# A change to a kernel

A Trainium2 kernel in raw Bass. Each change is traced through the code before it is run; then its result is given, and at the end why.

## The inputs

From the reference program:

~~~python
kernel_name = 'mk_metaformer_d1_conv_nchw256_0f2dba'
_drawn_inputs = setup_inputs
def setup_inputs(seed: int = 0):
    np.random.seed(seed)
    _w = jnp.asarray
    def _rec_inputs():
        import jax
        import jax.numpy as jnp
        _gk = jax.random.key(seed)
        x = -0.0009896 + 1 * jax.random.normal(jax.random.fold_in(_gk, 1), (2, 256, 56, 56), jnp.float32)
        return x
    x = _rec_inputs()
    def _L0_conv_setup():
        import jax, jax.numpy as jnp
        import numpy as np
        K = 7
        NH = 8
        def _window_start(L, k):
            i = jnp.arange(L)
            return jnp.clip(i - k // 2, 0, L - k)
        key = jax.random.key(seed)
        ks = jax.random.split(key, 5)
        B, C, H, W = (2, 256, 56, 56)
        return {'x': jax.random.normal(ks[0], (B, C, H, W), dtype=jnp.float32), 'w_qkv': jax.random.normal(ks[1], (3 * C, C), dtype=jnp.float32) * 0.02, 'b_qkv': jnp.zeros((3 * C,), dtype=jnp.float32), 'rpb': jax.random.normal(ks[2], (NH, 2 * K - 1, 2 * K - 1), dtype=jnp.float32) * 0.02, 'w_proj': jax.random.normal(ks[3], (C, C), dtype=jnp.float32) * 0.02, 'b_proj': jnp.zeros((C,), dtype=jnp.float32)}
    _L0_conv_all = _L0_conv_setup()
    _L0_conv_in = {k: v for k, v in _L0_conv_all.items() if k in ('w_qkv', 'b_qkv', 'rpb', 'w_proj', 'b_proj', )}
    del _L0_conv_all
    def _L0_ffn_setup():
        import jax, jax.numpy as jnp
        import numpy as np
        TOP_K = 2
        key = jax.random.key(seed)
        ks = jax.random.split(key, 4)
        B, L, D, H, E = (8, 4096, 256, 1024, 8)
        s = 0.02
        return {'x': jax.random.normal(ks[0], (B, L, D), jnp.float32), 'Wg': jax.random.normal(ks[1], (D, E), jnp.float32) * s, 'bg': jnp.zeros((E,), jnp.float32), 'W1': jax.random.normal(ks[2], (E, D, H), jnp.float32) * s, 'b1': jnp.zeros((E, H), jnp.float32), 'W2': jax.random.normal(ks[3], (E, H, D), jnp.float32) * s, 'b2': jnp.zeros((E, D), jnp.float32)}
    _L0_ffn_all = _L0_ffn_setup()
    _L0_ffn_in = {k: v for k, v in _L0_ffn_all.items() if k in ('Wg', 'bg', 'W1', 'b1', 'W2', 'b2', )}
    del _L0_ffn_all
    return {
        "x": x,
        "L0_conv_w_qkv": _L0_conv_in["w_qkv"],
        "L0_conv_b_qkv": _L0_conv_in["b_qkv"],
        "L0_conv_rpb": _L0_conv_in["rpb"],
        "L0_conv_w_proj": _L0_conv_in["w_proj"],
        "L0_conv_b_proj": _L0_conv_in["b_proj"],
        "L0_ffn_Wg": _L0_ffn_in["Wg"],
        "L0_ffn_bg": _L0_ffn_in["bg"],
        "L0_ffn_W1": _L0_ffn_in["W1"],
        "L0_ffn_b1": _L0_ffn_in["b1"],
        "L0_ffn_W2": _L0_ffn_in["W2"],
        "L0_ffn_b2": _L0_ffn_in["b2"],
    }
def setup_inputs(seed=0):
    import zlib
    import numpy as np
    out = dict(_drawn_inputs(seed))
    spreads = {'L0_conv_b_qkv': (0.0, 0.1),
     'L0_conv_b_proj': (0.0, 0.1),
     'L0_ffn_bg': (0.0, 0.1),
     'L0_ffn_b1': (0.0, 0.307),
     'L0_ffn_b2': (0.0, 0.1)}
    factors = {'L0_conv_w_qkv': 3.096, 'L0_conv_rpb': 28.237}
    for name, (base, spread) in spreads.items():
        noise = np.random.default_rng([zlib.crc32(name.encode()), seed]).standard_normal(out[name].shape)
        drawn = base * np.exp(spread * noise) if base else spread * noise
        out[name] = jnp.asarray(drawn.astype(out[name].dtype))
    for name, factor in factors.items():
        out[name] = (out[name] * factor).astype(out[name].dtype)
    return out
~~~

## The kernel

This version passes the check below. Parts that the changes do not touch are left out, as marked.

~~~python
import math
import concourse.bass as bass
from concourse import mybir
from contextlib import ExitStack
F32 = mybir.dt.float32
F16 = mybir.dt.float16
BF16 = mybir.dt.bfloat16
I32 = mybir.dt.int32
U32 = mybir.dt.uint32
ALU = mybir.AluOpType
ACT = mybir.ActivationFunctionType
AX = mybir.AxisListType
B, C, H, W = 2, 256, 56, 56
# ... lines 14 to 19 left out
QT = 112
# ... lines 21 to 29 left out
TPG = BAND // QT
# ... lines 31 to 41 left out
CHOICES = 2 * TOKENS
HT = ST // 2
NT = ((CHOICES + E * (HT - 1)) // HT + 1) // 2
PAIRS = E // 2
PAIR0 = NT - PAIRS - 3
# ... lines 47 to 49 left out
TAIL = C
ROW = TAIL + 1 + 2 * E
# ... lines 52 to 63 left out
    def sb(name, shape, dt):
        return c.enter_context(nc.sbuf_tensor("h_" + name, shape, dt))
# ... lines 66 to 108 left out
def stage_a(nc, x, wqkv, bqk, brow, rpb, w1, ident, rpb_pad, rpb_cols, qk_hi, qk_lo, v_rows, bias, w1s, ht, q_mask, k_mask,
            ident16, bproj, op):
    with ExitStack() as c:
        def sb(name, shape, dt):
            return c.enter_context(nc.sbuf_tensor(name, shape, dt))
# ... lines 114 to 125 left out
        xg = sb("a_x", [QT, 2, TPG, C], F32)
# ... lines 127 to 179 left out
        with nc.Block() as block:
            @block.sync
            def _(sp):
                def load(s, tok):
                    sp.dma_start(xg[:, s], x[bass.ds(tok, BAND), :].rearrange("(t p) c -> p t c", p=QT)
# ... lines 185 to 188 left out
                def step(s, tok, e, more):
# ... lines 190 to 192 left out
                    if e is not None:
# ... lines 194 to 232 left out
            def _(dve):
# ... lines 234 to 238 left out
                def normalise(s):
                    dve.wait_ge(x_in[s], 16)
                    dve.sem_inc(x_in[s], -16)
                    for t in range(TPG):
                        last = dve.bn_stats(st6[:, s, t, :], xg[:, s, t, :])
# ... lines 244 to 248 left out
                def scale(s):
# ... lines 250 to 254 left out
                    for t in range(TPG):
                        last = dve.tensor_scalar(xn[:, s, t, :], xg[:, s, t, :], st2[:, s, t, 0:1], rs[:, s, t:t + 1],
# ... lines 257 to 343 left out
            def _(act):
# ... lines 345 to 361 left out
                def step(s, e, ahead, last):
# ... lines 363 to 376 left out
                    if e is not None:
# ... lines 378 to 384 left out
                    if e is not None:
# ... lines 386 to 491 left out
    def sb(name, shape, dt):
        return c.enter_context(nc.sbuf_tensor("p_" + name, shape, dt))
# ... lines 494 to 501 left out
def opening(nc, c):
    def sb(name, shape, dt):
        return c.enter_context(nc.sbuf_tensor("o_" + name, shape, dt, side="right"))
    def sem(name):
        return c.enter_context(nc.semaphore("o_" + name))
    return {
# ... lines 508 to 513 left out
        "tok": sb("tok", [128, TOKENS // 128], I32),
# ... lines 515 to 525 left out
def stage_b(nc, qk_hi, qk_lo, v_rows, bias, q_mask, k_mask, ident16, attn, x, wproj, wg, bg, ident, consts, tri,
            tok_no, tile_consts, op, ht):
    with ExitStack() as c:
        def sb(name, shape, dt):
            return c.enter_context(nc.sbuf_tensor(name, shape, dt))
# ... lines 531 to 579 left out
        def tile_of(j):
            return j // SPT if j is not None and j < STEPS and j % SPT == 0 else None
        with nc.Block() as block:
            @block.sync
            def _(sp):
# ... lines 585 to 591 left out
                def pair(r, r0, r_next, r0_next):
                    for s in range(2):
                        for t in range(COLS):
                            n = s * COLS + t
                            sp.wait_ge(v_free, n + 1)
                            if r_next is None and n == COLS:
# ... lines 598 to 602 left out
                            elif r_next is not None:
                                load_values(sp, ht, v_rows, 0, t, r0_next)
                            if r_next is not None and t == 1:
                                sp.wait_ge(qk_used, s + 1)
                                load_half(s, r_next, r0_next)
                    if r_next is not None:
# ... lines 609 to 636 left out
            def _(pe):
# ... lines 638 to 641 left out
                def scores(j, opens):
# ... lines 643 to 648 left out
                    for u in range(2):
                        hp = 2 * (j % SPT) + u
                        for rows, q, k in ((128, q_st1, k_st1), (96, q_st2, k_st2)):
                            mm = pe.matmul(ps_s[:, j % 4, u * KEYS:(u + 1) * KEYS],
# ... lines 653 to 655 left out
                                           start=q is q_st1, stop=q is q_st2)
# ... lines 657 to 686 left out
                def pair(first, last):
# ... lines 688 to 691 left out
                    for k in range(STEPS + (V_LAG if last else 0)):
                        tr, va = (earlier(k, lag, first) for lag in (T_LAG, V_LAG))
                        if tr is not None and tr < STEPS:
# ... lines 695 to 698 left out
                        if va is not None:
                            take(pt_ok)
                        if tr is not None and tr < STEPS:
                            transposes(tr)
                        if va is not None:
# ... lines 704 to 711 left out
            def _(dve):
# ... lines 713 to 724 left out
                def pair(off, first, last):
# ... lines 726 to 754 left out
                    for k in range(STEPS + (FREE_LAG + 1 if last else 0)):
# ... lines 756 to 758 left out
                        if n is not None:
# ... lines 760 to 763 left out
                        if n is not None:
                            invert(n)
                        if ca is not None and ca < STEPS and ca % 2:
                            cast(ca - 1)
                            cast(ca)
                        if n is not None:
# ... lines 770 to 778 left out
            def _(act):
# ... lines 780 to 789 left out
                def pair(r, r0, r0_next, first, last):
                    used = 0
                    for k in range(STEPS + (STORE_LAG + 2 if last else 0)):
# ... lines 793 to 795 left out
                        for h in range(2):
                            n = tile_of(earlier(k, STORE_LAG + h, first))
                            if n is not None and not (last and k >= STORE_LAG + h and n >= TP - SP_TILES):
# ... lines 799 to 809 left out
                        if ev is not None and ev < STEPS:
                            used += 1
                            act.wait_ge(t_ok, used)
                            act.copy(pt_sb[:, ev % 4, :, :].rearrange("p m q -> p (m q)").bitcast(I32),
                                     ps_p[0:CK, ev % 2, :].bitcast(I32)).then_inc(pt_ok, 1)
# ... lines 815 to 822 left out
            def _(pool):
                pool.memset(p16[:, :, 2 * K2:2 * K2 + 32], 0.0).then_inc(clear, 1)
                def pair(first, last):
                    used = 0
                    for k in range(STEPS + (CAST_LAG if last else 0)):
                        j = earlier(k, CAST_LAG, first)
                        if j is not None and j < STEPS and j % 2:
# ... lines 830 to 839 left out
def stage_c(nc, x, attn, w2, b1, b2, ident16, x1_out, slots_dram, spare, carry, w2s, keep, op):
    with ExitStack() as c:
        def sb(name, shape, dt):
            return c.enter_context(nc.sbuf_tensor(name, shape, dt))
# ... lines 844 to 849 left out
        xs = sb("c_xs", [128, XS_RING, GPS, ROW], I32)
# ... lines 851 to 861 left out
        slot = sb("c_slot", [128, XS_RING, 2 * GPS], I32)
# ... lines 863 to 869 left out
        past = sb("c_past", [1, NT, E], F32)
        move = sb("c_move", [1, NT, E], F32)
        start = sb("c_start", [1, NT], F32)
        pad_no = sb("c_pad_no", [1, E], I32)
        expert_f = sb("c_expert_f", [1, NT], F32)
# ... lines 875 to 884 left out
        tile_no = tc[0:1, E + 1:E + 1 + NT]
        full_at = tc[0:1, E + 1 + NT:E + 1 + NT + MAXT]
# ... lines 887 to 925 left out
        with nc.Block() as block:
# ... lines 927 to 1084 left out
            def _(pool):
                def send(i):
                    pool.wait_ge(lo_ok, i + 1)
                    pool.wait_ge(row_ok, i + 1)
                    s = i % XS_RING
                    for b in range(2 * groups(i)):
                        pool.indirect_dma_start(out=slots_dram, out_offset=bass.IndirectOffsetOnAxis(
                            ap=slot[:, s, b:b + 1], axis=0), in_=xs[:, s, b // 2, :], in_offset=None).then_inc(sent[s], 16)
                for i in range(STEPS_C):
                    send(i)
# ... lines 1095 to 1097 left out
            def _(dve):
# ... lines 1099 to 1129 left out
                def choose(i):
# ... lines 1131 to 1137 left out
                    lg, top = xs_f[:, r, 0:n, TAIL + 1:TAIL + 1 + E], xs_f[:, r, 0:n, TAIL + 1 + E:ROW]
# ... lines 1139 to 1152 left out
                def place(i):
# ... lines 1154 to 1157 left out
                    link(dve.tensor_copy(xs[:, r, 0:n // 2, TAIL], tok_sb[:, begin(i):begin(i + 1)]))
# ... lines 1159 to 1162 left out
                def low_half(i):
                    r, n = i % XS_RING, groups(i)
                    dve.wait_ge(hi_ok, i + 1)
                    dve.tensor_tensor(xs16[:, r, 0:n, C:2 * C], xn[:, i % 2, 0:n], xs16[:, r, 0:n, 0:C], ALU.subtract
                                      ).then_inc(lo_ok, 1)
                def low_w2(p):
                    dve.wait_ge(w2_hi, p + 1)
                    dve.scalar_tensor_tensor(w2_part(1, p), w_in[:, p % 2], WSCALE, w2_part(0, p), ALU.mult, ALU.subtract
                                             ).then_inc(w2_free, 1)
                def tables():
                    dve.wait_ge(pos_ok, STEPS_C)
                    dve.tensor_copy(pad_no[:, :], carry[0:1, :]).then_inc(pad_ok, 1)
                    dve.memset(ones[:, :], 1.0)
                    dve.memset(n_end[:, 0:1], 0.0)
                    link(dve.tensor_tensor(cnt[:, :], carry[0:1, :], at_expert[:, 0:E], ALU.subtract))
                    link(dve.tensor_tensor(fill[:, :, :], cnt[:, :].rearrange("p (e a) -> p e a", a=1
                                                                              ).to_broadcast([1, E, MAXT]),
                                           full_at.rearrange("p (a n) -> p a n", a=1).to_broadcast([1, E, MAXT]), ALU.is_gt))
                    link(dve.tensor_reduce(n_t[:, :], fill[:, :, :], AX.X, ALU.add))
                    link(dve.tensor_tensor_scan(n_end[:, 1:E + 1], ones[:, :], n_t[:, :], 0.0, ALU.mult, ALU.add))
                    link(dve.scalar_tensor_tensor(first[:, :], n_end[:, :], -float(ST), at_expert, ALU.mult, ALU.add))
                    link(dve.tensor_tensor(past[:, :, :], tile_no.rearrange("p (t a) -> p t a", a=1).to_broadcast([1, NT, E]),
                                           n_end[:, 1:E + 1].rearrange("p (a e) -> p a e", a=1).to_broadcast([1, NT, E]),
                                           ALU.is_ge))
                    link(dve.tensor_reduce(expert_f[:, :], past[:, :, 0:E - 1], AX.X, ALU.add))
                    dve.tensor_copy(keep["tile_expert"][:, :], expert_f[:, :])
                    link(dve.tensor_tensor(jump[:, :], first[:, 1:E + 1], first[:, 0:E], ALU.subtract))
                    link(dve.tensor_tensor(move[:, :, :], past[:, :, :], jump[:, :].rearrange("p (a e) -> p a e", a=1
                                                                                            ).to_broadcast([1, NT, E]),
                                           ALU.mult))
                    link(dve.tensor_reduce(start[:, :], move[:, :, :], AX.X, ALU.add))
                    link(dve.scalar_tensor_tensor(keep["row_no"][:, :], tile_no, float(ST), start[:, :], ALU.mult, ALU.add))
                dve.memset(hot[:, :, :, :].rearrange("p s b e -> p (s b e)").bitcast(F32), 0.0).then_inc(ready, 1)
                for i in range(STEPS_C + 1):
                    if i < STEPS_C:
                        residual(i)
                        scales(i)
                    if i:
                        choose(i - 1)
                        low_half(i - 1)
                        place(i - 1)
                    if i < STEPS_C:
                        for p in parts[i]:
                            low_w2(p)
                tables()
def tables():
    import numpy as np
    p = np.arange(128)[:, None]
    route = [np.arange(E)[None] + 0 * p, CAP * np.arange(E)[None] + 0 * p]
    order = np.concatenate([np.arange(PAIR0), np.arange(NT - PAIRS, NT), np.arange(PAIR0, NT - PAIRS)])
    tiles = [CAP * np.arange(E + 1), order, ST * np.arange(MAXT) + HT, E - np.arange(E), HT * (np.arange(E) % 2)]
    tri = np.zeros((128, 2, 128), np.float32)
    tri[:, 0, :] = p < np.arange(128)[None]
    tri[:, 1, :] = 1
    spare = np.zeros((ST, ROW), np.int32)
    spare[:, TAIL] = TOKENS + np.arange(ST)
    tok_no = 128 * np.arange(TOKENS // 128)[None] + p
    return (np.concatenate(route, 1).astype(np.float32), np.concatenate(tiles)[None].astype(np.float32), tri,
            spare, tok_no.astype(np.int32))
C_CONSTS = 2 * E
T_CONSTS = E + 1 + NT + MAXT + 2 * E
def stage_e(nc, slots_dram, out, w1s, w2s, keep, tc, cf):
    with ExitStack() as c:
        def sb(name, shape, dt):
            return c.enter_context(nc.sbuf_tensor(name, shape, dt))
        def sem(name):
            return c.enter_context(nc.semaphore(name))
        U = 4
        LOOPED = NT // U * U - 2 * U
        assert LOOPED + 2 <= PAIR0
        halves = range(PAIR0, PAIR0 + PAIRS)
        id_e, b1_sb, b2_sb = keep["id"], keep["b1"], keep["b2"]
        tile_expert, row_no = keep["tile_expert"], keep["row_no"]
        xg = sb("e_xg", [128, U, 2, ROW], I32)
        xt = sb("e_xt", [128, 2, 2, 4, 128], F16)
        gf = sb("e_gf", [128, 4, ST], F32)
        g_hi = sb("e_g_hi", [128, 2, HC, ST], F16)
        g_lo = sb("e_g_lo", [128, 2, HC, ST], F16)
        y_f = sb("e_y_f", [128, 2, 2, C], F32)
        euler = sb("e_euler", [128, 2], F32)
# ... lines 1243 to 1248 stand in the diff
        some = sb("e_some", [1, E], F32)
        count = sb("e_count", [1, E], F32)
        ones = sb("e_ones", [1, E], F32)
        begins = sb("e_begins", [1, E], F32)
        pick = sb("e_pick", [1, E, E], F32)
        pick_no = sb("e_pick_no", [1, 2, E, E], F32)
        half_no = sb("e_half_no", [1, 2, E], F32)
        taken = sb("e_taken", [1, E], F32)
        full_no = sb("e_full_no", [1, 2, E], F32)
        half_expert = sb("e_half_expert", [1, E], I32)
        half_row = sb("e_half_row", [1, E], I32)
        ps_x = c.enter_context(nc.psum_tensor("e_ps_x", [128, 2 * 4 * 128], F16))
        ps_h = c.enter_context(nc.psum_tensor("e_ps_h", [128, 4, 512], F32))
        ps_y = c.enter_context(nc.psum_tensor("e_ps_y", [128, 2, 512], F32))
        xg16 = xg[:, :, :, :].bitcast(F16)
        xg_f = xg[:, :, :, :].bitcast(F32)
        def result(ends, s, h):
            return ps_h[:, h, 0:C] if ends else ps_y[:, s, h * C:(h + 1) * C]
        xg_in = [sem(f"e_xg_in{i}") for i in range(U)]
        xg_free = sem("e_xg_free")
        x_tr = sem("e_x_tr")
        xt_ok = sem("e_xt_ok")
        h_ok = sem("e_h_ok")
        g_ok = sem("e_g_ok")
        gs_ok = sem("e_gs_ok")
        y_ok = sem("e_y_ok")
        yf_ok = sem("e_yf_ok")
        y_out = sem("e_y_out")
        y_free = sem("e_y_free")
        y_done = sem("e_y_done")
        gap_ok = sem("e_gap_ok")
        sum_ok = sem("e_sum_ok")
        pow_ok = sem("e_pow_ok")
        gate_ok = sem("e_gate_ok")
        table_step = sem("e_table_step")
        halves_ok = sem("e_halves_ok")
        with nc.Block() as block:
            @block.sync
            def _(sp):
                def load(j, n):
                    row = sp.value_load(row_no[0:1, bass.ds(n, 1)], min_val=0, max_val=ROWS - ST)
                    sp.dma_start(xg[:, j], slots_dram[bass.ds(row, ST), :].rearrange("(h p) c -> p h c", p=128)
                                 ).then_inc(xg_in[j], 16)
                for j in range(U):
                    load(j, j)
                with sp.Fori(0, LOOPED // U - 1) as i:
                    for j in range(U):
                        sp.wait_ge(xg_free, 1)
                        sp.sem_inc(xg_free, -1)
                        load(j, U * (i + 1) + j)
                sp.wait_ge(halves_ok, 2)
                for n in range(LOOPED, NT):
                    sp.wait_ge(xg_free, 1)
                    sp.sem_inc(xg_free, -1)
                    if n not in halves:
                        load(n % U, n)
                        continue
                    for h in range(2):
                        u = 2 * (n - PAIR0) + h
                        row = sp.value_load(half_row[0:1, u:u + 1], min_val=0, max_val=ROWS - HT)
                        sp.dma_start(xg[:, n % U, h], slots_dram[bass.ds(row, HT), :]).then_inc(xg_in[n % U], 16)
            @block.gpsimd
            def _(pool):
                def weigh(j):
# ... lines 1313 to 1318 stand in the diff
                    pool.wait_ge(pow_ok, 1)
                    pool.sem_inc(pow_ok, -1)
                    pool.tensor_scalar(ex[:, :], ex[:, :], 1.0, None, ALU.add).then_inc(sum_ok, 1)
                    pool.wait_ge(sum_ok, 1)
                    pool.sem_inc(sum_ok, -1)
# ... lines 1324 to 1335 stand in the diff
                    pool.wait_ge(yf_ok, 1)
                    pool.sem_inc(yf_ok, -1)
                    for h in range(2):
                        last = pool.tensor_scalar(y_sb[:, s, h, :], y_f[:, s, h, :], gate[:, j, h:h + 1], None, ALU.mult)
# ... lines 1340 to 1345 stand in the diff
                            pool.wait_ge(y_done, 32 * n + 16)
                        scatter(j, h)
                def send_by_halves(j, n):
                    for h in range(2):
                        pool.wait_ge(yf_ok, h + 1)
                        pool.tensor_scalar(y_sb[:, j % 2, h, :], y_f[:, j % 2, h, :], gate[:, j, h:h + 1], None, ALU.mult
                                           ).then_inc(y_out, 1)
                        pool.wait_ge(y_out, h + 1)
                        if h == 0:
                            pool.wait_ge(y_done, 32 * n)
                        scatter(j, h)
                pool.memset(euler[:, :], math.e)
                pool.memset(invert[:, :], -1.0).then_inc(gate_ok, 1)
                pool.wait_ge(gate_ok, 1)
                pool.sem_inc(gate_ok, -1)
# ... lines 1361 to 1378 stand in the diff
                        send(n % U, n, n in halves)
                    else:
                        send_by_halves(n % U, n)
                pool.wait_ge(y_done, 32 * NT)
            @block.tensor
            def _(pe):
                def turn(m):
                    landed = 32 if m in halves else 16
                    pe.wait_ge(xg_in[m % U], landed)
                    pe.sem_inc(xg_in[m % U], -landed)
                    for h in range(2):
                        for q in range(4):
                            last = pe.transpose(ps_x[:, (4 * h + q) * 128:(4 * h + q + 1) * 128],
                                                xg16[:, m % U, h, q * 128:(q + 1) * 128], id_e[:, :])
                    last.then_inc(x_tr, 1)
                def up(m, e, first):
                    s = m % 2
                    pe.wait_ge(xt_ok, 1)
                    pe.sem_inc(xt_ok, -1)
                    for hc in range(HC):
                        if not first or hc >= 4:
                            pe.wait_ge(gs_ok, hc - 3 + (0 if first else HC))
                        n = 0
                        for k in range(KC):
                            for w, p in ((0, 0), (0, 1), (1, 0)):
                                a = k * FH + hc * 128
                                mm = pe.matmul(ps_h[:, hc % 4, 0:ST],
                                               w1s[:, bass.ds(e, 1), w, a:a + 128].rearrange("p a n -> p (a n)"),
                                               xt[:, s, :, 2 * p + k, :], start=n == 0, stop=n == 3 * KC - 1)
                                n += 1
                        mm.then_inc(h_ok, 1)
                    if not first:
                        pe.sem_inc(gs_ok, -HC)
                def down(m, s, experts, first=0, last=6 * HC):
                    for i in range(first, last):
                        h, n = i // (3 * HC), i % (3 * HC)
                        hc, (g, w) = n // 3, ((g_hi, 0), (g_hi, 1), (g_lo, 0))[n % 3]
                        a = hc * C
                        mm = pe.matmul(result(m == NT - 1, s, h), g[:, s, hc, h * 128:(h + 1) * 128],
                                       w2s[:, bass.ds(experts[h], 1), w, a:a + C].rearrange("p a n -> p (a n)"),
                                       start=n == 0, stop=n == 3 * HC - 1)
                        if n == 3 * HC - 1 and (h or m == NT - 1):
                            mm.then_inc(y_ok, 1)
                def up_halves(m, experts, now):
                    s = m % 2
                    pe.wait_ge(xt_ok, 1)
                    pe.sem_inc(xt_ok, -1)
                    pe.wait_ge(gs_ok, HC)
                    for hc in range(HC):
                        if hc >= 4:
                            pe.wait_ge(gs_ok, hc - 3 + HC)
                        for h, e in enumerate(experts):
                            n = 0
                            for k in range(KC):
                                for w, p in ((0, 0), (0, 1), (1, 0)):
                                    a = k * FH + hc * 128
                                    mm = pe.matmul(ps_h[:, hc % 4, h * HT:(h + 1) * HT],
                                                   w1s[:, bass.ds(e, 1), w, a:a + 128].rearrange("p a n -> p (a n)"),
                                                   xt[:, s, h, 2 * p + k, :], start=n == 0, stop=n == 3 * KC - 1)
                                    n += 1
                        mm.then_inc(h_ok, 1)
                        down(m - 1, (m - 1) % 2, now, 6 * hc, 6 * hc + 6)
                        if hc == 3:
                            turn(m + 1)
                    pe.sem_inc(gs_ok, -HC)
                def expert(n):
                    return pe.value_load(tile_expert[0:1, bass.ds(n, 1)], min_val=0, max_val=E - 1)
                def expert_of_half(u):
                    return pe.value_load(half_expert[0:1, u:u + 1], min_val=0, max_val=E - 1)
                turn(0)
                up(0, expert(0), True)
                turn(1)
                with pe.Fori(0, LOOPED // U) as i:
                    e = expert(U * i)
                    for j in range(U):
                        after = expert(U * i + j + 1)
                        up(j + 1, after, False)
                        turn(j + 2)
                        down(None, j % 2, (e, e))
                        e = after
# ... lines 1459 to 1461 left out
                for n in range(LOOPED, NT):
                    if n + 1 == NT:
# ... lines 1464 to 1470 left out
                    else:
                        e = expert(n + 1)
                        up(n + 1, e, False)
                        if n + 2 < NT:
# ... lines 1475 to 1478 left out
            def _(act):
                for n in range(NT):
# ... lines 1481 to 1502 left out
            def _(dve):
# ... lines 1504 to 1510 left out
                def half_tables():
                    at_expert = tc[0:1, 0:E]
                    k = E + 1 + NT + MAXT
# ... lines 1514 to 1537 left out
                def take_x(m, n, apart=False):
                    j, s = m % U, m % 2
# ... lines 1540 to 1547 left out
                    dve.tensor_copy(xt[:, s].rearrange("p h q n -> p (h q n)").bitcast(I32), ps_x[:, :].bitcast(I32)
                                    ).then_inc(xt_ok, 1)
                    for h in range(2):
                        last = dve.tensor_scalar(gap[:, j, h, :], xg_f[:, j, h, TAIL + 1 + E:TAIL + 3 + E],
                                                 xg_f[:, j, h, bass.ds(experts[h] + (TAIL + 1), 1)], 80.0, ALU.subtract, ALU.min)
# ... lines 1553 to 1594 left out
                for j in range(U):
# ... lines 1596 to 1598 left out
                with dve.Fori(1, LOOPED // U) as i:
                    for j in range(U):
                        split(1 - j % 2)
                        take_x(j + 2, U * i + j + 2)
                        take_y(j, U * i + j, False)
                dve.wait_ge(halves_ok, 2)
                for n in range(LOOPED, NT):
                    if n + 1 in halves:
                        split((n + 1) % 2, 0, 4)
                        take_x((n + 2) % U, n + 2, n + 2 in halves)
                        split((n + 1) % 2, 4, HC)
                    elif n + 1 < NT:
                        split((n + 1) % 2)
                        if n + 2 < NT:
                            take_x((n + 2) % U, n + 2, n + 2 in halves)
                    if n + 1 < NT:
                        take_y(n % U, n, False, n in halves)
# ... lines 1616 to 1637 left out
def program(nc, t, out):
# ... lines 1639 to 1646 left out
    slots = scratch("slots", [ROWS, ROW], I32)
    with ExitStack() as c:
# ... lines 1649 to 1660 left out
        keep = {n: c.enter_context(nc.sbuf_tensor(f"keep_{n}", shape, dt)) for n, shape, dt in (
            ("id", [128, 128], F16), ("b1", [128, E * HC], F32), ("b2", [128, E, C], F32),
            ("tile_expert", [1, NT], I32), ("row_no", [1, NT], I32), ("n_t", [1, E], F32), ("cnt", [1, E], F32))}
# ... lines 1664 to 1709 left out
~~~

## The check

Each version is built for the chip and then run in the instruction-level simulator with its race detector on. The run must end, and the outputs must be finite and agree with the reference within bounds. A version can fail by a data race, a semaphore race, a deadlock, NaN or inf, wrong values, a read of memory that it has not written, or a refusal by the build. The simulator fills memory that was never written with NaN and refuses most reads of bytes that still belong to an earlier tile.

## Change 1, to the kernel above

~~~diff
--- before.py
+++ after.py
@@ -1243,6 +1243,7 @@
         invert = sb("e_invert", [128, 2], F32)
         gap = sb("e_gap", [128, U, 2, 2], F32)
         ex = sb("e_ex", [128, 2], F32)
+        token = sb("e_token", [128, U, 2], I32)
         gate = sb("e_gate", [128, U, 2], F32)
         y_sb = sb("e_y", [128, 2, 2, C], F32)
         rest = sb("e_rest", [1, E], F32)
@@ -1313,6 +1314,7 @@
                     pool.wait_ge(gap_ok, 1)
                     pool.sem_inc(gap_ok, -1)
                     pool.tensor_tensor(ex[:, :], gap[:, j, :, 0], gap[:, j, :, 1], ALU.add).then_inc(sum_ok, 1)
+                    pool.tensor_copy(token[:, j, :], xg[:, j, :, TAIL]).then_inc(xg_free, 1)
                     pool.wait_ge(sum_ok, 1)
                     pool.sem_inc(sum_ok, -1)
                     pool.tensor_tensor(ex[:, :], euler[:, :], ex[:, :], ALU.pow).then_inc(pow_ok, 1)
@@ -1324,12 +1326,9 @@
                     pool.tensor_tensor(gate[:, j, :], ex[:, :], invert[:, :], ALU.pow).then_inc(gate_ok, 1)
                     pool.wait_ge(gate_ok, 1)
                     pool.sem_inc(gate_ok, -1)
-                def landed(n):
-                    pool.wait_ge(y_done, 32 * n)
-                    pool.sem_inc(xg_free, 1)
                 def scatter(j, h):
                     pool.indirect_dma_start(out=out, out_offset=bass.IndirectOffsetOnAxis(
-                        ap=xg[:, j, h, TAIL:TAIL + 1], axis=0), in_=y_sb[:, j % 2, h, :], in_offset=None,
+                        ap=token[:, j, h:h + 1], axis=0), in_=y_sb[:, j % 2, h, :], in_offset=None,
                         compute_op=ALU.add).then_inc(y_done, 16)
                 def send(j, n, apart=False):
                     s = j % 2
@@ -1340,6 +1339,8 @@
                     last.then_inc(y_out, 1)
                     pool.wait_ge(y_out, 1)
                     pool.sem_inc(y_out, -1)
+                    if n is not None:
+                        pool.wait_ge(y_done, 32 * n)
                     pool.sem_inc(y_free, 1)
                     for h in range(2):
                         if h and apart:
@@ -1361,18 +1362,13 @@
                 weigh(0)
                 weigh(1)
                 for j in range(U):
-                    if j:
-                        landed(j)
                     weigh((j + 2) % U)
-                    send(j, j)
+                    send(j, j if j else None)
                 with pool.Fori(1, LOOPED // U) as i:
                     for j in range(U):
-                        landed(U * i + j)
                         weigh((j + 2) % U)
                         send(j, U * i + j)
                 for n in range(LOOPED, NT):
-                    if n + 1 < NT:
-                        landed(n)
                     if n + 2 < NT:
                         weigh((n + 2) % U)
                     if n + 1 < NT:
~~~

### Trace

1. Hunks in order.
 - `token = sb("e_token", [128, U, 2], I32)`: new SBUF buffer, 32 bytes per partition, four slots.
 - `weigh`: a Pool copy of `xg[:, j, :, TAIL]` into `token[:, j, :]`, incrementing `xg_free`.
 - `landed` removed: it held a `y_done` wait at 32n and a sequencer `xg_free` increment.
 - `scatter`: offsets come from `token[:, j, h:h + 1]` instead of `xg`.
 - `send`: `wait_ge(y_done, 32 * n)` after the `y_out` wait, before the `y_free` increment.
 - Driver: the three `landed` calls go; the first `send` gets `None`.

2. Legality of the copy. Input `xg[:, j, :, TAIL]` is [128, 2], I32, step ROW = 256 + 1 + 16 = 273 elements; output `token[:, j, :]` is [128, 2], I32. Both are in SBUF, which GpSimd may touch, and the partitions come from dim 0. The values are row numbers around 6272 plus a small spare range, far below 2^24, so even an fp32 path is exact. The offset operand is [128, 1] I32, the shape it had before. Space: 32 bytes, small growth.

3. Does the copy read landed data? `weigh(m)` first waits `gap_ok`. The DVE's `take_x` copies `ps_x`, which PE's `turn(m)` wrote after `pe.wait_ge(xg_in[m % U], landed)` with 16, or 32 for split tiles. Then it reads `xg_f` for the gap. The line that waits `x_tr` and the one that increments `gap_ok` are left out. The old scatter relied on the same chain for its offsets. The printed part gives load, transpose, `ps_x` copy, gap, weigh, so the bytes are there in full before the copy.

4. Is `token` complete before the scatter reads it? Neither the copy nor its `xg_free` increment is waited on by Pool itself. The next wait, `sum_ok`, is met by the add issued before the copy, so it proves nothing. But `pow`, the plus 1.0 and the second `pow` follow, and `pool.wait_ge(gate_ok, 1)` waits on the last of them. The Trainium skill's GPSIMD page says an instruction completes only when all eight cores are done, and each core starts N+1 after its share of N; the queue is strict FIFO. So `gate_ok` implies that the copy's writes finished on every core. `weigh(m)` also comes two iterations before `send(m)`. Closed by `pool.wait_ge(gate_ok, 1)`.

5. Can `weigh(n + 2)` overwrite token slots that a scatter still reads? It writes slot (n+2)%4, last used by tile n-2.
 - n=2: `weigh(0)` for tile 4 overwrites tile 0's tokens. `send(1, 1)` ran before it and waited `y_done` >= 32, both scatters of tile 0.
 - n=4, first loop trip: slot 2, tile 2; `send(3, 3)` waited 96, tiles 0 to 2.
 - General: `send(n-1)` waited 32(n-1), covering tiles 0 to n-2.
 - Last: n = NT-3 weighs NT-1, over NT-5; `send(NT-4)` waited for tiles through NT-5.
 At each wait exactly 32n increments have been issued, so the full count means every one landed, as the Trainium skill's DMA page requires.

6. Does moving the wait let two accumulating scatters overlap? Scatter n adds into `out`, and its rows may repeat those of n-1. In `send(n)` the wait for 32n stands before both `scatter(j, h)` calls, so tile n-1 has landed. Tile 0 has no predecessor, hence `None`. Between the halves of one tile, `apart` still waits 32n+16; n is a Python integer there. The last tile goes through `send_by_halves`, which waits 32n at h == 0 and 32n+16 at h == 1, given the printed line above its `scatter`: its own `if h == 0` gate gives 32n, and its two halves meet on no further wait.

7. Correction to step 6: the 32n+16 line belongs to `send`, not to `send_by_halves`. The latter waits 32n once and issues both halves without a wait between, as before the change. NT-1 is not in `halves`, which ends at PAIR0 + PAIRS - 1 = NT-4, so its rows belong to one expert and its real tokens do not repeat. Nothing in that function changes except the offset source.

8. `y_sb`: the multiply in `send(n)` now writes `y_sb[:, n % 2]` before the wait for 32n. The slot's last reader is scatter n-2, and `send(n-1)` waited 32(n-1). For n=2 that is 32, tile 0. For `send_by_halves` at NT-1, `send(NT-2)` waited 32(NT-2), covering NT-3. No overwrite of data in flight.

9. `xg_free` counts. Before: `landed` for 1..NT-1, NT-1 increments. Now one per `weigh`: 2 + U + (LOOPED - U) + (NT - 2 - LOOPED) = NT. SP consumes (LOOPED//U - 1)·U + NT - LOOPED = NT - U. Each wait k loads tile k+3 (k from 1) and needs tile k-1 released; increments come in tile order 0, 1, 2 from Pool alone. Four remain at the end where three remained before. Could a wait be met by different increments? All come from one queue in order, and Pool could run ahead of SP before too: `landed(2)` never depended on SP's first wait. The form is unchanged.

10. Early release: who still reads `xg[:, j]` when the copy finishes? PE's transposes precede `ps_x` being copied. The gap's `tensor_scalar` precedes `gap_ok`. The scatter no longer reads it. Left-out `take_y` lines print no `xg` read. SP's reload follows the copy, by `sp.wait_ge(xg_free, 1)`.

11. Buffers the late release protected indirectly. `gap[:, j]` is rewritten by `take_x(m+4)`; the Pool add reading it precedes the copy whose completion releases the slot, so FIFO covers it. `ps_x`: `turn(m+1)` follows `up(m)`, which waits `xt_ok`. `xt[:, m % 2]`: `turn(m)` follows `up(m-1)` and so `up(m-2)` on PE. `ps_y`: `down(n)` follows `up(n+1)`, whose `xt_ok` came from `take_x(n+1)`, after `take_y(n-2)` on DVE. None needs the old timing. `xg_in[j]` is decremented before the transposes, so before a reload.

12. Deadlock? `send(n)` holds `y_free` until scatter n-1 lands, and that DMA is already issued, so it finishes alone. The release of `xg` comes earlier than before, and `weigh(n+2)` needs tiles whose slots `weigh(n-2)` freed. The cycle cannot close.

13. Weighing: no fault was found. The riskiest new access is the token slot rewritten in `weigh` while a scatter may read it, closed by `pool.wait_ge(y_done, 32 * n)` in the preceding `send`. The residue is the left-out DVE lines. The forecast is a pass.

Verdict before the run: it passes the check (chance of passing: 88 in 100).

### Result

The version passed the check. It also gave the right result on a Trainium2 chip.

## Why change 1 passed

A near version failed with a data race:

~~~text
RaceCondition: Single-core race (core 0)
WRITE(e_gap) without proper synchronization with prior op READ(e_gap) which is Pool instruction #365, but this WRITE is only synchronized with Pool instructions through #364.
Prior Instruction I-8701 :  PL TensorTensor out=[dt.float32@e_ex_set:[[2, 128], [1, 2]]] in=[dt.float32@e_gap_set:[[16, 128], [2, 2]], dt.float32@e_gap_set+1:[[16, 128], [2, 2]]] op=AluOpType.add  update:S[e_sum_ok]++1
[cut]
~~~

From that version to this one:

~~~diff
--- before.py
+++ after.py
@@ -1314,6 +1314,6 @@
                     pool.wait_ge(gap_ok, 1)
                     pool.sem_inc(gap_ok, -1)
+                    pool.tensor_tensor(ex[:, :], gap[:, j, :, 0], gap[:, j, :, 1], ALU.add).then_inc(sum_ok, 1)
                     pool.tensor_copy(token[:, j, :], xg[:, j, :, TAIL]).then_inc(xg_free, 1)
-                    pool.tensor_tensor(ex[:, :], gap[:, j, :, 0], gap[:, j, :, 1], ALU.add).then_inc(sum_ok, 1)
                     pool.wait_ge(sum_ok, 1)
                     pool.sem_inc(sum_ok, -1)
~~~

The easiest thing to break was `gap`. DVE's `take_x` writes slot j of `gap` again four tiles later. The chain that orders that write after Pool's read runs through `xg_free`: SP waits on it and reloads `xg`, PE transposes, and DVE takes the tile (its wait on `x_tr` is among the left-out lines). The old `landed` raised `xg_free` only after a `y_done` wait, far behind the read. Now the copy into `token` raises it, so that increment must also cover the `gap` read.

It does, because the `tensor_tensor` that reads `gap[:, j, :, 0]` stands before the copy. The Trainium skill gives GpSimd a strict FIFO per core and completes an instruction only when all eight cores are done. Both operands start at the same partition and span 128, so the copy's completion implies that the add has read `gap`.

The near version has these two lines swapped. Its message names the add reading `e_gap` as Pool #365 and says the write is synchronized only through #364, likely the copy with its `xg_free` increment. The printed part of the message does not name the writer; it is likely `take_x`'s `tensor_scalar`, the only printed write of `gap`.

The `token` slots are safe too: `pool.wait_ge(y_done, 32 * n)` in the preceding `send` covers their old scatters.

The trace in hindsight. Step 11 decided it: the add "precedes the copy whose completion releases the slot", exactly what the near version lacks.
Step 9 is false in "`landed` for 1..NT-1, NT-1 increments": the calls cover 1 to NT-2, so NT-2 increments. "three remained before" is false as well: NT-2 less NT-U, with U = 4, leaves two. The new total, NT, and the four left over are right.
Step 6 is false in "32n+16 at h == 1" for `send_by_halves`; step 7 corrects this. Step 7's "without a wait between" is false: `yf_ok` and `y_out` are waited on there; only a `y_done` wait is absent.
Step 11's "`turn(m+1)` follows `up(m)`" and "`down(n)` follows `up(n+1)`" are not exact for tiles in `halves`: `up_halves` calls `turn(m + 1)` at `hc == 3` and `down(m - 1, ...)` inside its own loop. Its `xt_ok` wait and the earlier tile's `up` still come first, so the conclusions hold.
Steps 3 and 10 rest on left-out DVE lines; the result settles both for this program.

To carry over. When an early buffer release moves onto a compute instruction, list every other buffer whose reuse was ordered through that semaphore, and check that its last compute reader on that engine is issued before the releasing instruction, and that a DMA reading it is waited for, as the scatters are here through `y_done`.
